# A change to a kernel

A Trainium2 kernel in raw Bass. Each change is traced through the code before it is run; then its result is given, and at the end why.

## The inputs

From the reference program:

~~~python
kernel_name = 'mk_recurrent_d1_jaxref_r8_1e2448'
~~~

The reference program's inputs, by name, type and shape:

~~~text
L0_attn_hidden_states: float32 [2, 512, 512]
L0_attn_in_proj_w: float32 [18560, 512]
L0_attn_conv_w: float32 [10240, 1, 4]
L0_attn_conv_b: float32 [10240]
L0_attn_dt_bias: float32 [128]
L0_attn_D: float32 [128]
L0_attn_norm_w: float32 [8192]
L0_attn_out_proj_w: float32 [512, 8192]
L0_ffn_w1: int32 [5504, 64]
L0_ffn_s1: float32 [11008]
L0_ffn_w2: int32 [5504, 64]
L0_ffn_s2: float32 [11008]
L0_ffn_w3: int32 [5504, 64]
L0_ffn_s3: float32 [11008]
~~~

## The kernel

This version passes the check below. Parts that the changes do not touch are left out, as marked.

~~~python
from contextlib import ExitStack
import concourse.bass as bass
from concourse import mybir
ALU = mybir.AluOpType
ACT = mybir.ActivationFunctionType
F32 = mybir.dt.float32
R32 = mybir.dt.float32r
I32 = mybir.dt.int32
P = 128
SEQS, SEQ, DIM = 2, 512, 512
KT = DIM // P
HEADS, HD = 128, 64
GROUPS, CHUNK = 8, 128
INTER = HEADS * HD
GCH = INTER // GROUPS
HALF = GCH // 2
GH = HEADS // GROUPS
NC = SEQ // CHUNK
TT = SEQS * SEQ // P
CONVS = GCH // P + 2
TILES = GCH // P
BODIES = SEQS * GROUPS
NQ = 4
Q_DT, Q_DEC, Q_CS, Q_CD = range(NQ)
EPS = 1e-5
DT_MIN, DT_MAX = 0.001, 100.0
# ... lines 27 to 32 stand in the diff
    def __init__(self, n, seq, group):
        self.n, self.seq, self.group = n, seq, group
    def plus(self, d):
        m = self.seq + d
        if m == self.seq:
            return self
        return Body(self.n + d, m % SEQS, self.group + m // SEQS if m // SEQS else self.group)
    def exists(self):
        return not isinstance(self.n, int) or 0 <= self.n < BODIES
    def is_number(self, n):
        return isinstance(self.n, int) and self.n == n
def at(body, k, d):
    k += d
    return body.plus(k // TILES), k % TILES
def wait(eng, sem, count):
    if isinstance(count, int) and count <= 0:
        return
    eng.wait_ge(sem, count)
FILL, DRAIN = Body(-1, 1, -1), Body(BODIES, 0, GROUPS)
def over_bodies(eng, step, ahead=None, begin=None, drain=None):
    for n in range(BODIES):
        for k in range(TILES):
# ... lines 55 to 63 left out
def group_exists(group):
    return not isinstance(group, int) or 0 <= group < GROUPS
# ... lines 66 to 79 left out
    for i, (a_hi, a_lo, b_hi, b_lo) in enumerate(terms):
        pe.matmul(dst, a_hi, b_hi, start=(i == 0), stop=False)
        pe.matmul(dst, a_hi, b_lo, start=False, stop=False)
        mm = pe.matmul(dst, a_lo, b_hi, start=False, stop=(i == len(terms) - 1))
    return mm
def by_head(ap):
    return ap.rearrange("p (c j d) -> p c j d", j=2, d=HD)
def per_token(hp, q, k, chunks):
    return (hp[:, q, k, :].rearrange("p (j c) -> p c j", j=2)[:, 0:chunks, :].unsqueeze(3)
            .broadcast_to((P, chunks, 2, HD)))
def build(nc, x, w_conv, w_gate, w_out, w_dt, conv_p, norm_p, head_p, consts, w1q, w1s, w3q, w3s,
          w2q, w2s, shifts, out):
    x_t = x.rearrange("b (t p) d -> (b t) p d", p=P)
    out_t = out.rearrange("b (t p) d -> (b t) p d", p=P)
    cs_d = nc.dram_tensor("cs_d", (SEQS, HEADS, SEQ), F32).ap()
    e_d = nc.dram_tensor("e_d", (SEQS, HEADS, SEQ), F32).ap()
    hp_d = nc.dram_tensor("hp_d", (SEQS, P, NQ, GROUPS, TILES, 2 * NC), F32).ap()
    mamba_d = nc.dram_tensor("mamba_d", (TT, P, DIM), F32).ap()
    with ExitStack() as ctx:
        def sem(name):
            return ctx.enter_context(nc.semaphore(name))
        def alloc(stack, name, shape, dt=F32):
            return stack.enter_context(nc.sbuf_tensor(name, [P] + shape, dt))
        ident = alloc(ctx, "ident", [P])
        mask = alloc(ctx, "mask", [P])
        xn_hi = alloc(ctx, "xn_hi", [KT, SEQS * SEQ], R32)
        xn_lo = alloc(ctx, "xn_lo", [KT, SEQS * SEQ], R32)
        main = ExitStack()
        conv_hi = [alloc(main, f"conv_hi{i}", [KT, P], R32) for i in range(3)]
        conv_lo = [alloc(main, f"conv_lo{i}", [KT, P], R32) for i in range(3)]
        raw_x = alloc(main, "raw_x", [2, DIM])
        raw_b = alloc(main, "raw_b", [DIM])
        raw_g = alloc(main, "raw_g", [DIM])
        raw_o = alloc(main, "raw_o", [DIM])
        z = alloc(main, "z", [3, SEQ])
        b_t = alloc(main, "b_t", [SEQ])
        cw_all = alloc(main, "cw_all", [GROUPS, CONVS, 5])
        gate_hi = [alloc(main, f"gate_hi{h}", [KT, HALF], R32) for h in range(2)]
        gate_lo = [alloc(main, f"gate_lo{h}", [KT, HALF], R32) for h in range(2)]
        c_t = alloc(main, "c_t", [2, SEQ])
        nw_all = alloc(main, "nw_all", [GROUPS, TILES])
        dc_all = alloc(main, "dc_all", [GROUPS, TILES])
        xt = alloc(main, "xt", [4, SEQ])
        gm = alloc(main, "gm", [NC, CHUNK])
        b_tok = alloc(main, "b_tok", [NC, P])
        gate = alloc(main, "gate", [4, SEQ])
        lm = [alloc(main, f"lm{i}", [2 * NC, CHUNK]) for i in range(3)]
        hp = [alloc(main, f"hp{h}", [NQ, TILES, 2 * NC]) for h in range(2)]
        rstd = alloc(main, "rstd", [NC])
        rstd_sum = alloc(main, "rstd_sum", [NC])
# ... lines 130 to 132 left out
        x_in = alloc(pre, "x_in", [TT, DIM])
        stage = alloc(pre, "stage", [NQ, GROUPS, TILES, 2 * NC])
        wdt_raw = alloc(pre, "wdt_raw", [KT, P])
        wdt_hi = alloc(pre, "wdt_hi", [KT, P], R32)
# ... lines 137 to 139 left out
        wdt_lo = alloc(pre, "wdt_lo", [KT, P], R32)
        heads = alloc(pre, "heads", [3])
        d_row = alloc(pre, "d_row", [P])
        pick = alloc(pre, "pick", [2, P // 2])
        bn = alloc(pre, "bn", [TT, 6])
        mv = alloc(pre, "mv", [TT, 2])
        ln_r = alloc(pre, "ln_r", [TT])
        ones = alloc(pre, "ones", [CHUNK])
        pre.close()
        wout_hi, wout_lo = [], []
        for h in range(2):
            wout_hi.append(alloc(main, f"wout_hi{h}", [4, DIM], R32))
            wout_lo.append(alloc(main, f"wout_lo{h}", [4, DIM], R32))
            if h == 0:
                acc = alloc(main, "acc", [TT, DIM])
        sq = alloc(main, "sq", [SEQ])
        sq_sum = alloc(main, "sq_sum", [SEQ])
        y_hi = alloc(main, "y_hi", [2, SEQ], R32)
        y_lo = alloc(main, "y_lo", [2, SEQ], R32)
        yt = alloc(main, "yt", [2, SEQ])
        ec = [alloc(main, f"ec{i}", [(NC - 1) * CHUNK]) for i in range(2)]
        xdt = alloc(main, "xdt", [NC * P])
# ... lines 162 to 171 stand in the diff
        w2_lo = alloc(ctx, "w2_lo", [MT + 1, DIM], R32)
        h_hi = alloc(ctx, "h_hi", [MT + 1, SEQS * SEQ], R32)
# ... lines 174 to 179 stand in the diff
        qt_bank = bank[4:8]
        x_in_s = [sem(f"x_in_s{i}") for i in range(TT)]
        ident_in = sem("ident_in")
        small_in = sem("small_in")
        wdt_in = sem("wdt_in")
        bn_done = sem("bn_done")
        lnr_done = sem("lnr_done")
        xn_done = sem("xn_done")
        xnt_done = sem("xnt_done")
        xnhi_done = sem("xnhi_done")
        xnlo_done = sem("xnlo_done")
        wdt_s = sem("wdt_s")
        wdtlo_s = sem("wdtlo_s")
        dtp_done = sem("dtp_done")
        pick_done = sem("pick_done")
        dmm_done = sem("dmm_done")
        dc_done = sem("dc_done")
        pa = sem("pa")
        pd = sem("pd")
        qt_tr = sem("qt_tr")
        qt_ev = sem("qt_ev")
        cs_out = [sem(f"cs_out{b}") for b in range(SEQS)]
# ... lines 202 to 211 left out
        ec_in = [sem(f"ec_in{i}") for i in range(2)]
        whi_x, whi_b, whi_g, whi_o = sem("whi_x"), sem("whi_b"), sem("whi_g"), sem("whi_o")
        ws_o = sem("ws_o")
        wlo_x, wlo_b, wlo_g, wlo_o = sem("wlo_x"), sem("wlo_b"), sem("wlo_g"), sem("wlo_o")
        xp_done, bp_done = sem("xp_done"), sem("bp_done")
        tap0_x, tap0_b = sem("tap0_x"), sem("tap0_b")
        taps_x, taps_b = sem("taps_x"), sem("taps_b")
        xs_done, bs_done = sem("xs_done"), sem("bs_done")
        gate_done = sem("gate_done")
        gev_done = sem("gev_done")
        gs_done = sem("gs_done")
        gm_mm, gm_done = sem("gm_mm"), sem("gm_done")
        bt_mm, bt_done = sem("bt_mm"), sem("bt_done")
        ss_mm, rs_done, rv_done = sem("ss_mm"), sem("rs_done"), sem("rv_done")
        tx_done = sem("tx_done")
        xdt_done, xw_done = sem("xdt_done"), sem("xw_done")
        min_done, exp_done, sc_done = sem("min_done"), sem("exp_done"), sem("sc_done")
        yd_done, yo_done = sem("yd_done"), sem("yo_done")
        st_mm, st0_done, st1_done, st_done = sem("st_mm"), sem("st0_done"), sem("st1_done"), sem("st_done")
        y1_done, t0_done, add_done, yg_done = sem("y1_done"), sem("t0_done"), sem("add_done"), sem("yg_done")
        hi_done, lo_done, sq_done, sqa_done = sem("hi_done"), sem("lo_done"), sem("sq_done"), sem("sqa_done")
        o_done = sem("o_done")
# ... lines 234 to 240 stand in the diff
        fhi_done = [sem(f"fhi_done{i}") for i in range(3)]
        flo_done = [sem(f"flo_done{i}") for i in range(3)]
        up_done = sem("up_done")
        fs_done = sem("fs_done")
        fm_done = sem("fm_done")
        hhi_done = sem("hhi_done")
        hlo_done = sem("hlo_done")
        dn_done = sem("dn_done")
        g_done = sem("g_done")
        r1_done = sem("r1_done")
        r2_done = sem("r2_done")
        s_in = [sem(f"s_in{i}") for i in range(2)]
        o_out = [sem(f"o_out{i}") for i in range(2)]
        def sums(body):
            return ps_x if body.is_number(BODIES - 1) else ps_g
        block = ctx.enter_context(nc.Block())
        N_SOFT = 3
        N_EXPS = NC + 1
        N_CUM = 4 + NC
        def z_bc(body, i):
            return xt[:, 3, :] if body.n == 0 and i == 1 else z[:, 2, :]
        def wait_hp(eng, body):
# ... lines 263 to 266 left out
        def store_out(sp, t):
            sp.wait_ge(r2_done, t + 1)
            sp.dma_start(out_t[t], fh[:, t % 2, :]).then_inc(o_out[t % 2], 16)
        @block.sync
        def _(sp):
            for t in range(NC):
                sp.dma_start(x_in[:, t, :], x_t[t]).then_inc(x_in_s[t], 16)
# ... lines 274 to 319 left out
                    sp.dma_start(mamba_d[0:NC].rearrange("t p d -> p t d"), acc[:, 0:NC, :]).then_inc(mamba_out, 16)
            def load_x(kx):
                wait(sp, wlo_x, kx - 1)
                sp.dma_start(raw_x[:, kx % 2, :], w_conv[0, X_POS[kx]]).then_inc(rawx_in[kx % 2], 16)
            def load_gate(pos):
                wait(sp, wlo_g, pos)
                sp.dma_start(raw_g[:, :], w_gate[0, pos]).then_inc(rawg_in, 16)
            sp.dma_start(raw_b[:, :], w_conv[0, BC_POS[0]]).then_inc(rawb_in, 16)
            load_x(0)
            load_gate(0)
            for t in range(NC, TT):
                sp.dma_start(x_in[:, t, :], x_t[t]).then_inc(x_in_s[t], 16)
            load_x(1)
            sp.wait_ge(wlo_b, 1)
            sp.dma_start(raw_b[:, :], w_conv[0, BC_POS[1]]).then_inc(rawb_in, 16)
            load_gate(1)
            load_gate(2)
            load_x(2)
            load_rows(FILL, 5)
            load_gate(3)
            load_x(3)
            load_rows(FILL, 6)
# ... lines 342 to 370 stand in the diff
            for t in range(TT):
                if t == 0:
                    sp.wait_ge(hlo_done, 2 * (MT + 1))
                    sp.wait_ge(mamba_out, 16 * SEQS)
# ... lines 375 to 381 stand in the diff
            for k in range(2):
                sp.wait_ge(o_out[k], 16 * TT // 2)
        @block.tensor
        def _(pe):
            def fp32_chunks(dst, lhs, rhs, chunks):
                for c in chunks:
                    mm = pe.matmul(dst[:, c * P:(c + 1) * P], lhs(c), rhs(c), start=True, stop=True)
                return mm
            def project_bc(bd, i):
                pe.wait_ge(wlo_b, 2 * bd.n + i + 1)
                t = slice(bd.seq * SEQ, (bd.seq + 1) * SEQ)
                split_mm(pe, ps_g[:, :], [
                    (conv_hi[2][:, q, :], conv_lo[2][:, q, :], xn_hi[:, q, t], xn_lo[:, q, t])
                    for q in range(KT)]).then_inc(bp_done, 1)
            def y_off(body, k):
                n = TILES * body.n + k
                pv, kp = at(body, k, -1)
                if pv.exists():
                    pe.wait_ge(st_done, n)
                    pe.wait_ge(y1_done, n)
                    fp32_chunks(ps_y, lambda c: state[:, c - 1, :], lambda c: c_t[:, pv.seq, c * P:(c + 1) * P],
                                range(1, NC)).then_inc(yo_done, 1)
            def conv(body, k):
                bd, kx = at(body, k, 3)
                if bd.exists():
# ... lines 407 to 410 left out
                    split_mm(pe, ps_a[:, :], [
                        (conv_hi[kx % 2][:, q, :], conv_lo[kx % 2][:, q, :], xn_hi[:, q, t], xn_lo[:, q, t])
                        for q in range(KT)]).then_inc(xp_done, 1)
# ... lines 414 to 430 left out
            def gate_mm(body, k):
                nx = body.plus(1)
                bd, kg = at(body, k, 2)
                if bd.exists():
# ... lines 435 to 449 left out
                    split_mm(pe, ps_g[:, :], [
                        (gate_hi[kg // 4][:, q, o], gate_lo[kg // 4][:, q, o], xn_hi[:, q, t], xn_lo[:, q, t])
                        for q in range(KT)]).then_inc(gate_done, 1)
# ... lines 453 to 535 left out
            def turn(t):
                pe.wait_ge(xn_done, t + 1)
                wait(pe, xnlo_done, t - 3)
                for k in range(KT):
                    mm = pe.transpose(bank[4 + t % 4][:, k * P:(k + 1) * P], x_in[:, t, k * P:(k + 1) * P], ident[:, :])
                mm.then_inc(xnt_done, 1)
            def steps_dt(b, dst):
                pe.wait_ge(xnhi_done, NC * (b + 1))
                pe.wait_ge(xnlo_done, NC * (b + 1))
                split_mm(pe, dst[:, :], [
                    (wdt_hi[:, k, :], wdt_lo[:, k, :], xn_hi[:, k, b * SEQ:(b + 1) * SEQ],
                     xn_lo[:, k, b * SEQ:(b + 1) * SEQ]) for k in range(KT)]).then_inc(dtp_done, 1)
# ... lines 548 to 579 left out
            def up(m, k, rows, b, i, last=1):
                t = slice(b * SEQ, (b + 1) * SEQ)
                pe.wait_ge(flo_done[i], m + 1)
                wait(pe, fm_done, 2 * m - 2 + b)
                mm = split_mm(pe, bank[4 * k + 2 * b + i][0:rows, :], [
                    (up_hi[i][k][:, kk, 0:rows], up_lo[i][k][:, kk, 0:rows], xn_hi[:, kk, t], xn_lo[:, kk, t])
                    for kk in range(KT)])
# ... lines 587 to 597 left out
            def tile(m, k, rows):
                for b in range(SEQS):
                    for i in range(2):
                        up(m, k, rows, b, i)
            over_tiles(pe, tile)
            rows = [P] * MT + [MREST]
            for t in range(TT):
                if t == 0:
                    pe.wait_ge(hlo_done, 2 * MT)
                    pe.wait_ge(flo_done[2], MT)
                wait(pe, g_done, t - 3)
                for m, r in enumerate(rows):
                    if t == 0 and m == MT:
                        pe.wait_ge(hlo_done, 2 * (MT + 1))
                        pe.wait_ge(flo_done[2], MT + 1)
                    o = slice(t * P, (t + 1) * P)
                    for i, (a, b) in enumerate(((h_hi, w2_hi), (h_hi, w2_lo), (h_lo, w2_hi))):
                        mm = pe.matmul(bank[4 + t % 4][:, :], a[0:r, m, o], b[0:r, m, :],
                                       start=(m == 0 and i == 0), stop=(m == MT and i == 2))
                mm.then_inc(dn_done, 1)
        @block.scalar
        def _(act):
            def round_x(body, k):
                bd, kx = at(body, k, 4)
                if bd.exists():
# ... lines 623 to 625 left out
                    act.activation(conv_hi[kx % 2][:, :, :], raw_x[:, kx % 2, :].rearrange("p (k j) -> p k j", k=KT),
                                   ACT.Copy).then_inc(whi_x, 1)
# ... lines 628 to 637 left out
            def round_bc(body, k):
                for bd, i in bc_piece(body, k):
                    act.wait_ge(rawb_in, 16 * (2 * bd.n + i + 1))
                    wait(act, bp_done, 2 * bd.n + i)
                    act.activation(conv_hi[2][:, :, :], raw_b[:, :].rearrange("p (k j) -> p k j", k=KT),
                                   ACT.Copy).then_inc(whi_b, 1)
            def round_gate(body, k):
                for group, pos in gate_piece(body, k):
                    act.wait_ge(rawg_in, 16 * (8 * group + pos + 1))
                    wait(act, gate_done, 2 * TILES * (group - 1) + TILES + (4 if pos < 4 else 8))
                    act.activation(gate_hi[pos // 4][:, pos % 4, :], raw_g[:, :], ACT.Copy).then_inc(whi_g, 1)
            def round_out(body, k):
                for group, pos in out_piece(body, k):
# ... lines 651 to 660 left out
                    act.activation(raw_o[:, :], raw_o[:, :], ACT.Copy, scale=nw_all[:, group, pos:pos + 1]
                                   ).then_inc(ws_o, 1)
                    act.wait_ge(ws_o, TILES * group + pos + 1)
                    act.activation(wout_hi[pos // 4][:, pos % 4, :], raw_o[:, :], ACT.Copy).then_inc(whi_o, 1)
# ... lines 665 to 690 left out
            def gate_raw(body, k):
                bd, kg = at(body, k, 2)
                if bd.exists():
# ... lines 694 to 696 left out
                    act.activation(gate[:, kg % 4, :], ps_g[:, :], ACT.Copy).then_inc(gev_done, 1)
# ... lines 698 to 729 left out
            def work_b(body, k):
# ... lines 731 to 735 left out
                if pv.exists():
                    act.wait_ge(yg_done, n)
                    wait(act, o_done, n - 2)
                    act.activation(y_hi[:, kp % 2, :], yt[:, kp % 2, :], ACT.Copy).then_inc(hi_done, 1)
# ... lines 740 to 758 left out
            def round_xn(b):
                for t in range(NC * b, NC * b + NC):
                    act.wait_ge(xnt_done, t + 1)
                    act.activation(xn_hi[:, :, t * P:(t + 1) * P],
                                   bank[4 + t % 4][:, :].rearrange("p (k j) -> p k j", k=KT), ACT.Copy
# ... lines 764 to 788 left out
            def first_hp():
                for q in range(NQ):
                    act.wait_ge(qt_tr, q + 1)
                    act.activation(hp[0][:, q, :, :].rearrange("p k (j c) -> p c k j", c=NC),
                                   qt_bank[q][:, :].rearrange("p (c g k j) -> p g c k j", c=NC, g=GROUPS, j=2)[:, 0],
                                   ACT.Copy, scale=-1.0 if q == Q_CS else 1.0).then_inc(hp0_ev, 1)
# ... lines 795 to 801 left out
            act.activation(wdt_hi[:, :, :], wdt_raw[:, :, :], ACT.Copy).then_inc(wdt_s, 1)
# ... lines 803 to 816 left out
            silu_x(Body(0, 0, 0), 0)
            silu_bc(Body(0, 0, 0), 0)
            silu_bc(Body(0, 0, 0), 1)
            gate_raw(FILL, 6)
            silu_x(Body(0, 0, 0), 1)
            work_a(FILL, 7)
            raw_x_conv(FILL, 7)
            round_x(FILL, 7)
            soft_exp(1, ps_y)
            gate_raw(FILL, 7)
            soft_ln(1)
            def begin(k):
                if k == 1:
                    decays(1)
            def send_hp(k):
                for b in range(SEQS):
                    if k == b + 1:
                        act.wait_ge(qt_ev, NQ * (b + 1))
                        act.dma_start(hp_d[b], stage[:, :, :, :, :]).then_inc(hp_out, 16)
            def step(body, k):
                work_a(body, k)
                weights(body, k)
# ... lines 839 to 867 stand in the diff
                    wait(act, fm_done, 2 * m + b - 1)
                    act.activation(fa[0:rows, b, :], bank[4 * k + 2 * b][0:rows, :], ACT.Silu).then_inc(fs_done, 1)
            def hidden(m, k, rows):
                for b in range(SEQS):
                    act.wait_ge(fm_done, 2 * m + b + 1)
                    act.activation(h_hi[0:rows, m, b * SEQ:(b + 1) * SEQ], fh[0:rows, b, :],
                                   ACT.Copy).then_inc(hhi_done, 1)
            staggered(act, unpack, hidden, silus_up)
            for t in range(TT):
                act.wait_ge(dn_done, t + 1)
                if t == 0:
                    act.wait_ge(hlo_done, 2 * (MT + 1))
                wait(act, o_out[t % 2], 16 * (t // 2))
                act.activation(fh[:, t % 2, :], bank[4 + t % 4][:, :], ACT.Silu).then_inc(g_done, 1)
        @block.vector
        def _(dve):
            def taps(bd, pos, dst, src, ready, done, i):
                dve.wait_ge(ready, i + 1)
                for d in range(1, 4):
                    if d > 1:
                        dve.wait_ge(done, 3 * i + d - 1)
                    dve.scalar_tensor_tensor(dst[:, d:SEQ], src[:, 0:SEQ - d], cw_all[:, bd.group, pos, 3 - d:4 - d],
                                             dst[:, d:SEQ], ALU.mult, ALU.add).then_inc(done, 1)
            def mask_gm(body, k):
                n = TILES * body.n + k
                nx = body.plus(1)
                if k == 7 and nx.exists():
                    dve.wait_ge(gm_mm, nx.n + 1)
                    wait(dve, sc_done, n + 1)
                    dve.tensor_tensor(gm[:, :, :], ps_g[:, :].rearrange("p (c l) -> p c l", c=NC),
                                      mask[:, :].unsqueeze(1).broadcast_to((P, NC, CHUNK)), ALU.mult
                                      ).then_inc(gm_done, 1)
            def smallest(body, k):
                bd, kr = at(body, k, 2)
                if bd.exists():
# ... lines 903 to 906 left out
                    dve.scalar_tensor_tensor(lm[m % 3][:, :, :],
                                             hp[bd.seq][:, Q_CS, kr, :].unsqueeze(2).broadcast_to((P, 2 * NC, CHUNK)),
                                             -1.0, lm[m % 3][:, :, :], ALU.mult, ALU.min).then_inc(min_done, 1)
            def scores(body, k):
                bd, k1 = at(body, k, 1)
                if bd.exists():
# ... lines 913 to 917 left out
                    dve.scalar_tensor_tensor(lm_c, lm_c, 1.0, gm[:, :, :].rearrange("p c l -> p (c l)").unsqueeze(1)
                                             .broadcast_to((P, 2, SEQ)), ALU.mult, ALU.mult).then_inc(sc_done, 1)
            def step(body, k):
# ... lines 921 to 924 left out
                if k == 1 and before.exists():
                    dve.wait_ge(ss_mm, before.n + 1)
                    wait(dve, rv_done, before.n)
                    dve.tensor_scalar(rstd_sum[:, :], sums(before)[:, 0:NC], EPS, None, ALU.add).then_inc(rs_done, 1)
                if body.exists():
# ... lines 930 to 933 left out
                    dve.tensor_tensor(by_head(xdt[:, :]), by_head(ps_x[:, :]),
                                      per_token(hp[body.seq], Q_DT, k, NC), ALU.mult).then_inc(xdt_done, 1)
                    wait(dve, st_mm, n)
                    dve.tensor_tensor(by_head(xw[:, :]), by_head(ps_x[:, 0:(NC - 1) * P]),
                                      per_token(hp[body.seq], Q_DEC, k, NC - 1), ALU.mult).then_inc(xw_done, 1)
                if pv.exists():
                    dve.wait_ge(yo_done, n)
                    dve.wait_ge(ec_in[kp % 2], 32 * (TILES // 2 * pv.n + kp // 2 + 1))
                    dve.tensor_tensor(ec[kp % 2][:, :], ps_y[:, P:NC * P], ec[kp % 2][:, :], ALU.mult
# ... lines 943 to 953 left out
                if k == 2 and before.exists():
# ... lines 955 to 958 left out
                    for c in range(NC):
                        t = NC * before.seq + c
                        dve.scalar_tensor_tensor(acc[:, t, :], ps_o[c][:, :], rstd[:, c:c + 1], acc[:, t, :],
                                                 ALU.mult, ALU.add).then_inc(acc_done, 1)
# ... lines 963 to 966 left out
                if body.exists():
# ... lines 968 to 970 left out
                    dve.scalar_tensor_tensor(yt[:, k % 2, :], xt[:, k % 4, :], dc_all[:, body.group, k:k + 1], ps_y[:, :],
                                             ALU.mult, ALU.add).then_inc(y1_done, 1)
                if body.exists():
# ... lines 974 to 976 left out
                    for c in range(1, NC - 1):
                        dve.wait_ge((st0_done, st1_done)[c - 1], n + 1 if c == 1 else 2 * n + 2)
                        for j in range(2):
                            o = slice(HD * j, HD * j + HD)
                            ins = dve.scalar_tensor_tensor(
                                state[:, c, o], state[:, c - 1, o], hp[body.seq][:, Q_CD, k, NC * j + c:NC * j + c + 1],
                                ps_x[:, c * P + HD * j:c * P + HD * j + HD], ALU.mult, ALU.add)
# ... lines 984 to 1000 left out
            def norm(b):
                dve.wait_ge(lnr_done, 2 * b + 2)
                for t in range(NC * b, NC * b + NC):
                    dve.tensor_scalar(x_in[:, t, :], x_in[:, t, :], mv[:, t, 0:1], ln_r[:, t:t + 1], ALU.subtract,
                                      ALU.mult).then_inc(xn_done, 1)
            def low_xn(b):
                for t in range(NC * b, NC * b + NC):
                    dve.wait_ge(xnhi_done, t + 1)
                    o = slice(t * P, (t + 1) * P)
                    dve.tensor_tensor(xn_lo[:, :, o], bank[4 + t % 4][:, :].rearrange("p (k j) -> p k j", k=KT),
                                      xn_hi[:, :, o].bitcast(F32), ALU.subtract).then_inc(xnlo_done, 1)
            def relu_dt(b, src):
                dve.wait_ge(pa, (N_SOFT + N_EXPS) * b + 1)
                dve.tensor_scalar(qt[Q_DT][:, half[b], :].rearrange("p c l -> p (c l)"), src[:, :],
                                  heads[:, 0:1], 0.0, ALU.add, ALU.max).then_inc(pd, 1)
            def cumulate(b):
# ... lines 1017 to 1019 left out
                dve.tensor_tensor(qt[Q_DT][:, half[b], :], qt[Q_DT][:, half[b], :], ecs[:, half[b], :],
                                  ALU.add).then_inc(pd, 1)
# ... lines 1022 to 1025 left out
                dve.tensor_scalar(qt[Q_CD][:, half[b], :], qt[Q_DT][:, half[b], :], heads[:, 2:3], None,
                                  ALU.mult).then_inc(pd, 1)
                dve.wait_ge(pd, n_pd + 3)
                for c in range(NC * b, NC * b + NC):
                    dve.tensor_tensor_scan(qt[Q_CS][:, c, :], ones[:, :], qt[Q_CD][:, c, :], 0.0, ALU.mult,
                                           ALU.add).then_inc(pd, 1)
            def weigh(b):
                dve.wait_ge(pa, (N_SOFT + N_EXPS) * (b + 1))
                dve.wait_ge(pd, (N_CUM + 2) * b + N_CUM)
                dve.tensor_tensor(qt[Q_DEC][:, half[b], :], qt[Q_DEC][:, half[b], :], qt[Q_DT][:, half[b], :],
                                  ALU.mult).then_inc(pd, 1)
                dve.tensor_copy(qt[Q_CD][:, half[b], :],
                                ecs[:, half[b], CHUNK - 1:CHUNK].broadcast_to((P, NC, CHUNK))).then_inc(pd, 1)
            def stage_hp(b):
                if b:
                    dve.wait_ge(hp_out, 16 * b)
                for q in range(NQ):
# ... lines 1043 to 1047 left out
                    if q == Q_CS:
                        dve.tensor_scalar(dst, src, -1.0, None, ALU.mult).then_inc(qt_ev, 1)
# ... lines 1050 to 1070 left out
            cumulate(0)
            taps(first, BC_POS[0], z_bc(first, 0), ps_g, tap0_b, taps_b, 0)
            taps(first, X_POS[0], z[:, 0, :], ps_a, tap0_x, taps_x, 0)
            weigh(0)
            low_xn(1)
            taps(first, BC_POS[1], z_bc(first, 1), ps_g, tap0_b, taps_b, 1)
            dve.wait_ge(dmm_done, 1)
            for j in range(2):
                o = slice(HD * j, HD * j + HD)
                dve.tensor_copy(dc_all[o, :, :], ps_x[o, o].rearrange("p (g k) -> p g k", g=GROUPS)
                                ).then_inc(dc_done, 1)
            dve.wait_ge(dc_done, 2)
            taps(first, X_POS[1], z[:, 1, :], ps_a, tap0_x, taps_x, 1)
            smallest(FILL, 6)
            stage_hp(0)
            mask_gm(FILL, 7)
            scores(FILL, 7)
            smallest(FILL, 7)
            taps(first, X_POS[2], z[:, 0, :], ps_a, tap0_x, taps_x, 2)
            relu_dt(1, ps_y)
            def begin(k):
                if k == 1:
# ... lines 1093 to 1128 stand in the diff
                    wait(dve, hlo_done, 2 * m + b - 1)
                    dve.tensor_tensor(fh[0:rows, b, :], bank[4 * k + 2 * b + 1][0:rows, :], fa[0:rows, b, :],
                                      ALU.mult).then_inc(fm_done, 1)
            staggered(dve, unpack, hidden)
            for t in range(TT):
                dve.wait_ge(g_done, t + 1)
# ... lines 1135 to 1141 stand in the diff
            pool.memset(neg_half[:, :], -0.5).then_inc(init_p, 1)
            pool.memset(one[:, :], 1.0).then_inc(init_p, 1)
            def deviation(b):
                t = slice(NC * b, NC * b + NC)
                pool.wait_ge(bn_done, 2 * NC * (b + 1))
                pool.tensor_scalar(ln_r[:, t], mv[:, t, 1], EPS, None, ALU.add).then_inc(lnr_done, 1)
                if b == 0:
                    pool.wait_ge(init_p, 1)
                pool.wait_ge(lnr_done, 2 * b + 1)
                pool.tensor_tensor(ln_r[:, t], ln_r[:, t], neg_half[:, t], ALU.pow).then_inc(lnr_done, 1)
            def low_x(kx):
                pool.wait_ge(whi_x, kx + 1)
                pool.tensor_tensor(conv_lo[kx % 2][:, :, :], raw_x[:, kx % 2, :].rearrange("p (k j) -> p k j", k=KT),
                                   conv_hi[kx % 2][:, :, :].bitcast(F32), ALU.subtract).then_inc(wlo_x, 1)
            def low_bc(i):
                pool.wait_ge(whi_b, i + 1)
                pool.tensor_tensor(conv_lo[2][:, :, :], raw_b[:, :].rearrange("p (k j) -> p k j", k=KT),
                                   conv_hi[2][:, :, :].bitcast(F32), ALU.subtract).then_inc(wlo_b, 1)
            def split_gate(pos):
                pool.wait_ge(rawg_in, 16 * (pos + 1))
                pool.tensor_copy(gate_hi[pos // 4][:, pos % 4, :], raw_g[:, :]).then_inc(whi_g, 1)
                pool.wait_ge(whi_g, pos + 1)
                pool.tensor_tensor(gate_lo[pos // 4][:, pos % 4, :], raw_g[:, :],
                                   gate_hi[pos // 4][:, pos % 4, :].bitcast(F32), ALU.subtract).then_inc(wlo_g, 1)
            def step(body, k):
# ... lines 1167 to 1173 left out
                if pv.exists():
                    pool.wait_ge(t0_done, n)
                    pool.wait_ge(y1_done, n)
                    pool.tensor_tensor(yt[:, kp % 2, P:SEQ], yt[:, kp % 2, P:SEQ], ec[kp % 2][:, :], ALU.add
# ... lines 1178 to 1180 left out
                    pool.tensor_tensor(yt[:, kp % 2, :], yt[:, kp % 2, :], gate[:, kp % 4, :], ALU.mult
                                       ).then_inc(yg_done, 1)
                bd, kx = at(body, k, 4)
                if bd.exists():
                    pool.wait_ge(whi_x, TILES * bd.n + kx + 1)
                    pool.tensor_tensor(conv_lo[kx % 2][:, :, :],
                                       raw_x[:, kx % 2, :].rearrange("p (k j) -> p k j", k=KT),
                                       conv_hi[kx % 2][:, :, :].bitcast(F32), ALU.subtract).then_inc(wlo_x, 1)
                for bd, i in bc_piece(body, k):
                    pool.wait_ge(whi_b, 2 * bd.n + i + 1)
                    pool.tensor_tensor(conv_lo[2][:, :, :], raw_b[:, :].rearrange("p (k j) -> p k j", k=KT),
# ... lines 1192 to 1200 left out
                if pv.exists() and kp > 0:
                    pool.wait_ge(sq_done, n)
                    wait(pool, sqa_done, (TILES - 1) * pv.n + kp - 1)
                    pool.tensor_tensor(sq_sum[:, :], sq_sum[:, :], sq[:, :], ALU.add).then_inc(sqa_done, 1)
                if pv.exists():
                    pool.wait_ge(hi_done, n)
                    wait(pool, o_done, n - 2)
                    pool.tensor_tensor(y_lo[:, kp % 2, :], yt[:, kp % 2, :], y_hi[:, kp % 2, :].bitcast(F32),
                                       ALU.subtract).then_inc(lo_done, 1)
                if k == 6 and body.is_number(0):
                    pool.wait_ge(hp_out, 16 * SEQS)
                    pool.wait_ge(qt_tr, NQ * SEQS)
                    pool.memset(acc[:, :, :], 0.0).then_inc(zero_done, 1)
            deviation(0)
            low_bc(0)
            low_x(0)
            deviation(1)
            split_gate(0)
            low_x(1)
            low_bc(1)
            split_gate(1)
            split_gate(2)
            split_gate(3)
            low_x(2)
# ... lines 1225 to 1248 stand in the diff
                    t = slice(b * SEQ, (b + 1) * SEQ)
                    pool.wait_ge(hhi_done, 2 * m + b + 1)
# ... lines 1251 to 1256 stand in the diff
    with eng.Fori(1, MT // 2) as i:
        for k in range(2):
            tile(i * 2 + k, k, P)
    tile(MT, MT % 2, MREST)
UP, DOWN = (0, 1), (2,)
def staggered(eng, unpack, hidden, early=None):
    if early:
        early(0, 0, P)
# ... lines 1265 to 1283 stand in the diff
    import concourse.bacc as bacc
    from concourse.bass_utils import run_bass_kernel_spmd as run
    a = {k[3:]: np.asarray(v) for k, v in inputs.items()}
    keep = np.ascontiguousarray
    wt = a["attn_in_proj_w"].T
    g_w = wt[:, 0:INTER]
    x_w = wt[:, INTER:2 * INTER].reshape(DIM, GROUPS, 8, P)
    b_w = wt[:, 2 * INTER:2 * INTER + GROUPS * P].reshape(DIM, GROUPS, 1, P)
    c_w = wt[:, 2 * INTER + GROUPS * P:2 * INTER + 2 * GROUPS * P].reshape(DIM, GROUPS, 1, P)
    def conv_order(x, b, c, axis):
        parts = np.split(x, 8, axis)
        return np.concatenate([parts[0], b, parts[1], c] + parts[2:], axis)
    w_conv = conv_order(x_w, b_w, c_w, 2).reshape(KT, P, GROUPS, CONVS, P).transpose(2, 3, 1, 0, 4)
    w_gate = g_w.reshape(KT, P, GROUPS, 2, HALF).transpose(2, 3, 0, 1, 4)
    w_out = a["attn_out_proj_w"].T.reshape(GROUPS, 8, P, DIM)
    w_dt = wt[:, 2 * INTER + 2 * GROUPS * P:].reshape(KT, P, HEADS).transpose(1, 0, 2)
    cwb = np.concatenate([a["attn_conv_w"][:, 0, :], a["attn_conv_b"][:, None]], 1)
    cx = cwb[0:INTER].reshape(GROUPS, 8, P, 5)
    cb = cwb[INTER:INTER + GROUPS * P].reshape(GROUPS, 1, P, 5)
    cc = cwb[INTER + GROUPS * P:].reshape(GROUPS, 1, P, 5)
    conv_p = conv_order(cx, cb, cc, 1).transpose(2, 0, 1, 3)
    norm_p = a["attn_norm_w"].reshape(GROUPS, 8, P).transpose(2, 0, 1)
# ... lines 1306 to 1308 left out
    def up(w, s):
        q = w.reshape(HIDDEN, KT, 64).transpose(2, 1, 0)
        sc = s.reshape(HIDDEN, KT, 2).transpose(2, 1, 0)
        return (np.broadcast_to(q[None], (2, 64, KT, HIDDEN)).reshape(P, KT, HIDDEN),
                np.broadcast_to(sc[:, None], (2, 64, KT, HIDDEN)).reshape(P, KT, HIDDEN))
    w1q, w1s = up(a["ffn_w1"], a["ffn_s1"])
    w3q, w3s = up(a["ffn_w3"], a["ffn_s3"])
    rows = a["ffn_w2"].shape[0]
    w2q = np.broadcast_to(a["ffn_w2"][:, None], (rows, 2, 64)).reshape(DIM, HIDDEN).T
    w2s = np.broadcast_to(a["ffn_s2"][:, None], (2 * rows, 64)).reshape(DIM, HIDDEN).T
    low = (np.arange(P)[:, None] + HIDDEN * np.arange(DIM)[None, :]) // 64 % 2
    shifts = np.stack([np.where(low, 28, 0), np.where(low, 28, 4)]).astype(np.int32)
    ins = dict(x=a["attn_hidden_states"], w_conv=w_conv.reshape(GROUPS, CONVS, P, DIM),
               w_gate=w_gate.reshape(GROUPS, 8, P, DIM), w_out=w_out, w_dt=w_dt, conv_p=conv_p, norm_p=norm_p,
               head_p=head_p, consts=consts, w1q=w1q, w1s=w1s, w3q=w3q, w3s=w3s, w2q=w2q, w2s=w2s, shifts=shifts)
# ... lines 1324 to 1328 left out
    args["out"] = nc.dram_tensor("out_dram", (SEQS, SEQ, DIM), F32, kind="ExternalOutput").ap()
    build(nc, **args)
    return run(nc, [arrays], core_ids=[0]).results[0]["out_dram"]
~~~

## The check

Each version is built for the chip and then run in the instruction-level simulator with its race detector on. The run must end, and the outputs must be finite and agree with the reference within bounds. A version can fail by a data race, a semaphore race, a deadlock, NaN or inf, wrong values, a read of memory that it has not written, or a refusal by the build. The simulator fills memory that was never written with NaN and refuses most reads of bytes that still belong to an earlier tile.

## Change 1, to the kernel above

~~~diff
--- before.py
+++ after.py
@@ -27,6 +27,8 @@
 HIDDEN = 1376
 MT = HIDDEN // P
 MREST = HIDDEN - MT * P
+SH = 4
+Q_BUFS = (2, 1, 1)
 X_POS = [0, 2, 4, 5, 6, 7, 8, 9]
 BC_POS = [1, 3]
 class Body:
@@ -162,10 +164,8 @@
         xw = alloc(main, "xw", [(NC - 1) * P])
         state = alloc(main, "state", [NC - 1, P])
         main.close()
-        q_raw = [alloc(ctx, f"q_raw{i}", [DIM], I32) for i in range(3)]
-        q_s = [alloc(ctx, f"q_s{i}", [DIM]) for i in range(3)]
-        shl = alloc(ctx, "shl", [DIM], I32)
-        shr = alloc(ctx, "shr", [DIM], I32)
+        q_raw = [[alloc(ctx, f"q_raw{i}{k}", [DIM], I32) for k in range(Q_BUFS[i])] for i in range(3)]
+        q_s = [[alloc(ctx, f"q_s{i}{k}", [DIM]) for k in range(Q_BUFS[i])] for i in range(3)]
         up_hi = [[alloc(ctx, f"up_hi{i}{k}", [KT, P], R32) for k in range(2)] for i in range(2)]
         up_lo = [[alloc(ctx, f"up_lo{i}{k}", [KT, P], R32) for k in range(2)] for i in range(2)]
         w2_hi = alloc(ctx, "w2_hi", [MT + 1, DIM], R32)
@@ -174,6 +174,7 @@
         h_lo = alloc(ctx, "h_lo", [MT + 1, SEQS * SEQ], R32)
         fa = alloc(ctx, "fa", [2, DIM])
         fh = alloc(ctx, "fh", [2, DIM])
+        sh = alloc(ctx, "sh", [2, SH], I32)
         bank = [ctx.enter_context(nc.psum_tensor(f"bank{i}", [P, 512], F32)) for i in range(8)]
         ps_a, ps_g, ps_x, ps_y = bank[0:4]
         ps_o = bank[4:8]
@@ -234,7 +235,7 @@
         zero_done = sem("zero_done")
         acc_done = sem("acc_done")
         mamba_out = sem("mamba_out")
-        q_in = [sem(f"q_in{i}") for i in range(3)]
+        q_in = [[sem(f"q_in{i}{k}") for k in range(Q_BUFS[i])] for i in range(3)]
         sh_in = sem("sh_in")
         nib_done = [sem(f"nib_done{i}") for i in range(3)]
         val_done = [sem(f"val_done{i}") for i in range(3)]
@@ -342,29 +343,30 @@
             load_gate(4)
             load_gate(5)
             step(FILL, 7)
-            def load_up(m, m_rows):
+            def load_up(m, k, m_rows):
                 for i, (wq, ws) in enumerate(((w1q, w1s), (w3q, w3s))):
-                    wait(sp, flo_done[i], m)
-                    v = [t[:, :].rearrange("p (k j) -> p k j", k=KT)[:, :, 0:m_rows] for t in (q_raw[i], q_s[i])]
-                    sp.dma_start(v[0], wq[:, :, bass.ds(m * P, m_rows)]).then_inc(q_in[i], 16)
-                    sp.dma_start(v[1], ws[:, :, bass.ds(m * P, m_rows)]).then_inc(q_in[i], 16)
+                    kb = k % Q_BUFS[i]
+                    wait(sp, flo_done[i], m + 1 - Q_BUFS[i])
+                    v = [up_cols(t, m_rows) for t in (q_raw[i][kb], q_s[i][kb])]
+                    sp.dma_start(v[0], wq[:, :, bass.ds(m * P, m_rows)]).then_inc(q_in[i][kb], 16)
+                    sp.dma_start(v[1], ws[:, :, bass.ds(m * P, m_rows)]).then_inc(q_in[i][kb], 16)
             def load_down(m, m_rows):
                 wait(sp, flo_done[2], m)
-                sp.dma_start(q_raw[2][0:m_rows, :], w2q[bass.ds(m * P, m_rows), :]).then_inc(q_in[2], 16)
-                sp.dma_start(q_s[2][0:m_rows, :], w2s[bass.ds(m * P, m_rows), :]).then_inc(q_in[2], 16)
+                sp.dma_start(q_raw[2][0][0:m_rows, :], w2q[bass.ds(m * P, m_rows), :]).then_inc(q_in[2][0], 16)
+                sp.dma_start(q_s[2][0][0:m_rows, :], w2s[bass.ds(m * P, m_rows), :]).then_inc(q_in[2][0], 16)
             def ahead(s):
                 if s == 4:
                     sp.wait_ge(xp_done, TILES * BODIES)
-                    load_up(0, P)
+                    sp.dma_start(sh[:, :, :], shifts[:, :, 0:SH].rearrange("s p c -> p s c")).then_inc(sh_in, 16)
+                    load_up(0, 0, P)
+                if s == 5:
+                    load_up(1, 1, P)
                     load_down(0, P)
-                    sp.dma_start(shl[:, :], shifts[0]).then_inc(sh_in, 16)
-                    sp.dma_start(shr[:, :], shifts[1]).then_inc(sh_in, 16)
             over_bodies(sp, step, ahead)
-            load_up(1, P)
             sp.wait_ge(acc_done, NC * BODIES)
             sp.dma_start(mamba_d[NC:TT].rearrange("t p d -> p t d"), acc[:, NC:TT, :]).then_inc(mamba_out, 16)
             def load_q(m, k, rows):
-                load_up(m, rows)
+                load_up(m, k, rows)
                 load_down(m - 1, P)
             over_tiles(sp, load_q, 2)
             load_down(MT, MREST)
@@ -375,7 +377,7 @@
                 wait(sp, r2_done, t - 1)
                 wait(sp, o_out[t % 2], 16 * (t // 2))
                 sp.dma_start(fa[:, t % 2, :], mamba_d[t]).then_inc(s_in[t % 2], 16)
-                sp.dma_start(q_s[t % 2][:, :], x_t[t]).then_inc(s_in[t % 2], 16)
+                sp.dma_start(q_s[t % 2][0][:, :], x_t[t]).then_inc(s_in[t % 2], 16)
                 if t:
                     store_out(sp, t - 1)
             store_out(sp, TT - 1)
@@ -839,29 +841,29 @@
                 if body.n == 0:
                     send_hp(k)
                 work_b(body, k)
-            def unpack(m, k, rows, parts):
+            def unpack(m, k, h, rows, parts):
                 for i in parts:
                     act.wait_ge(val_done[i], m + 1)
                     if i < 2:
                         wait(act, up_done, 2 * m - 2)
                         act.activation(up_hi[i][k][:, :, 0:rows],
-                                       q_s[i][:, :].rearrange("p (k j) -> p k j", k=KT)[:, :, 0:rows],
+                                       up_cols(q_s[i][k % Q_BUFS[i]], rows),
                                        ACT.Copy).then_inc(fhi_done[i], 1)
                     else:
-                        act.activation(w2_hi[0:rows, m, :], q_s[i][0:rows, :], ACT.Copy).then_inc(fhi_done[i], 1)
+                        act.activation(w2_hi[0:rows, m, :], q_s[i][0][0:rows, :], ACT.Copy).then_inc(fhi_done[i], 1)
             def ahead(s):
                 if s == 5:
                     act.wait_ge(bs_done, 2 * BODIES)
                     act.wait_ge(wlo_g, 8 * GROUPS)
                     act.wait_ge(wlo_o, TILES * GROUPS)
                 if s in (5, 6):
-                    unpack(0, 0, P, UP[s - 5:s - 4])
+                    unpack(0, 0, 0, P, UP[s - 5:s - 4])
             def drain(k):
                 if k == 1:
-                    unpack(1, 1, P, UP)
+                    unpack(1, 1, 0, P, UP)
             over_bodies(act, step, ahead, begin, drain=drain)
             act.wait_ge(acc_done, NC * BODIES)
-            unpack(0, 0, P, DOWN)
+            unpack(0, 0, 0, P, DOWN)
             def silus_up(m, k, rows):
                 for b in range(SEQS):
                     act.wait_ge(up_done, 2 * m + b + 1)
@@ -1093,36 +1095,35 @@
                     cumulate(1)
                 if k == 2:
                     stage_hp(1)
-            def unpack(m, k, rows, parts):
+            def unpack(m, k, h, rows, parts):
                 for i in parts:
-                    dve.wait_ge(q_in[i], 32 * (m + 1))
+                    if isinstance(m, int) and m == 0:
+                        dve.wait_ge(sh_in, 16)
                     if i < 2:
-                        cols = [t[:, :].rearrange("p (k j) -> p k j", k=KT)[:, :, 0:rows] for t in (q_raw[i], q_s[i])]
-                        dve.tensor_scalar(cols[0][0:64], cols[0][0:64], 4, None,
+                        kb = k % Q_BUFS[i]
+                        dve.wait_ge(q_in[i][kb], 32 * (h + 1) if Q_BUFS[i] > 1 else 32 * (m + 1))
+                        q, sc = up_cols(q_raw[i][kb], rows), up_cols(q_s[i][k % Q_BUFS[i]], rows)
+                        dve.tensor_scalar(q, q, sh[:, 0, 0:1], sh[:, 1, 0:1], ALU.logical_shift_left,
                                           ALU.arith_shift_right).then_inc(nib_done[i], 1)
-                        dve.tensor_scalar(cols[0][64:128], cols[0][64:128], 28, 28, ALU.logical_shift_left,
-                                          ALU.arith_shift_right).then_inc(nib_done[i], 1)
+                        dve.wait_ge(nib_done[i], m + 1)
+                        dve.scalar_tensor_tensor(sc, q, 1.0, sc, ALU.mult, ALU.mult).then_inc(val_done[i], 1)
                     else:
-                        cols = [q_raw[i][0:rows, :], q_s[i][0:rows, :]]
-                        if isinstance(m, int) and m == 0:
-                            dve.wait_ge(sh_in, 32)
-                        dve.tensor_tensor(cols[0], cols[0], shl[0:rows, :], ALU.logical_shift_left).then_inc(nib_done[i], 1)
-                        dve.wait_ge(nib_done[i], 2 * m + 1)
-                        dve.tensor_tensor(cols[0], cols[0], shr[0:rows, :], ALU.arith_shift_right).then_inc(nib_done[i], 1)
-                for i in parts:
-                    cols = ([t[:, :].rearrange("p (k j) -> p k j", k=KT)[:, :, 0:rows] for t in (q_raw[i], q_s[i])]
-                            if i < 2 else [q_raw[i][0:rows, :], q_s[i][0:rows, :]])
-                    dve.wait_ge(nib_done[i], 2 * m + 2)
-                    dve.scalar_tensor_tensor(cols[1], cols[0], 1.0, cols[1], ALU.mult, ALU.mult
-                                             ).then_inc(val_done[i], 1)
+                        dve.wait_ge(q_in[i][0], 32 * (m + 1))
+                        for c in range(SH):
+                            q = q_raw[i][0][0:rows, :].rearrange("p (j c) -> p c j", c=SH)[:, c, :]
+                            dve.tensor_scalar(q, q, sh[0:rows, 0, c:c + 1], sh[0:rows, 1, c:c + 1],
+                                              ALU.logical_shift_left, ALU.arith_shift_right).then_inc(nib_done[i], 1)
+                        dve.wait_ge(nib_done[i], SH * m + SH)
+                        dve.scalar_tensor_tensor(q_s[i][0][0:rows, :], q_raw[i][0][0:rows, :], 1.0,
+                                                 q_s[i][0][0:rows, :], ALU.mult, ALU.mult).then_inc(val_done[i], 1)
             def ahead(s):
                 if s in (5, 6):
-                    unpack(0, 0, P, UP[s - 5:s - 4])
+                    unpack(0, 0, 0, P, UP[s - 5:s - 4])
             def drain(k):
                 if k == 1:
-                    unpack(1, 1, P, UP)
+                    unpack(1, 1, 0, P, UP)
             over_bodies(dve, step, ahead, begin, drain=drain)
-            unpack(0, 0, P, DOWN)
+            unpack(0, 0, 0, P, DOWN)
             def hidden(m, k, rows):
                 for b in range(SEQS):
                     dve.wait_ge(fs_done, 2 * m + b + 1)
@@ -1135,7 +1136,7 @@
                 dve.wait_ge(s_in[t % 2], 32 * (t // 2 + 1))
                 dve.tensor_tensor(fh[:, t % 2, :], fh[:, t % 2, :], fa[:, t % 2, :], ALU.mult).then_inc(r1_done, 1)
                 dve.wait_ge(r1_done, t + 1)
-                dve.scalar_tensor_tensor(fh[:, t % 2, :], fh[:, t % 2, :], 1.0, q_s[t % 2][:, :], ALU.mult, ALU.add
+                dve.scalar_tensor_tensor(fh[:, t % 2, :], fh[:, t % 2, :], 1.0, q_s[t % 2][0][:, :], ALU.mult, ALU.add
                                          ).then_inc(r2_done, 1)
         @block.gpsimd
         def _(pool):
@@ -1225,24 +1226,23 @@
             split_gate(4)
             low_x(3)
             split_gate(5)
-            def unpack(m, k, rows, parts):
+            def unpack(m, k, h, rows, parts):
                 for i in parts:
                     pool.wait_ge(fhi_done[i], m + 1)
                     if i < 2:
-                        v = q_s[i][:, :].rearrange("p (k j) -> p k j", k=KT)[:, :, 0:rows]
-                        pool.tensor_tensor(up_lo[i][k][:, :, 0:rows], v, up_hi[i][k][:, :, 0:rows].bitcast(F32),
+                        pool.tensor_tensor(up_lo[i][k][:, :, 0:rows], up_cols(q_s[i][k % Q_BUFS[i]], rows), up_hi[i][k][:, :, 0:rows].bitcast(F32),
                                            ALU.subtract).then_inc(flo_done[i], 1)
                     else:
-                        pool.tensor_tensor(w2_lo[0:rows, m, :], q_s[i][0:rows, :], w2_hi[0:rows, m, :].bitcast(F32),
+                        pool.tensor_tensor(w2_lo[0:rows, m, :], q_s[i][0][0:rows, :], w2_hi[0:rows, m, :].bitcast(F32),
                                            ALU.subtract).then_inc(flo_done[i], 1)
             def ahead(s):
                 if s in (5, 6):
-                    unpack(0, 0, P, UP[s - 5:s - 4])
+                    unpack(0, 0, 0, P, UP[s - 5:s - 4])
             def drain(k):
                 if k == 2:
-                    unpack(1, 1, P, UP)
+                    unpack(1, 1, 0, P, UP)
             over_bodies(pool, step, ahead, drain=drain)
-            unpack(0, 0, P, DOWN)
+            unpack(0, 0, 0, P, DOWN)
             pool.wait_ge(mamba_out, 16 * SEQS)
             def hidden(m, k, rows):
                 for b in range(SEQS):
@@ -1251,6 +1251,8 @@
                     pool.tensor_tensor(h_lo[0:rows, m, t], fh[0:rows, b, :], h_hi[0:rows, m, t].bitcast(F32),
                                        ALU.subtract).then_inc(hlo_done, 1)
             staggered(pool, unpack, hidden)
+def up_cols(t, rows):
+    return t[:, :].rearrange("p (k j) -> p k j", k=KT)[:, :, 0:rows]
 def over_tiles(eng, tile, first=1):
     if first == 1:
         tile(1, 1, P)
@@ -1265,19 +1267,19 @@
     hidden(0, 0, P)
     with eng.Fori(1, MT // 2) as i:
         for k in range(2):
-            unpack(i * 2 + k, k, P, UP)
+            unpack(i * 2 + k, k, i, P, UP)
             if early:
                 early(i * 2 + (k - 1), 1 - k, P)
-            unpack(i * 2 + (k - 1), 1 - k, P, DOWN)
+            unpack(i * 2 + (k - 1), 1 - k, i, P, DOWN)
             hidden(i * 2 + (k - 1), 1 - k, P)
-    unpack(MT, MT % 2, MREST, UP)
+    unpack(MT, MT % 2, MT // 2, MREST, UP)
     if early:
         early(MT - 1, (MT - 1) % 2, P)
-    unpack(MT - 1, (MT - 1) % 2, P, DOWN)
+    unpack(MT - 1, (MT - 1) % 2, 0, P, DOWN)
     hidden(MT - 1, (MT - 1) % 2, P)
     if early:
         early(MT, MT % 2, MREST)
-    unpack(MT, MT % 2, MREST, DOWN)
+    unpack(MT, MT % 2, 0, MREST, DOWN)
     hidden(MT, MT % 2, MREST)
 def kernel(**inputs):
     import numpy as np
~~~

### Trace

1. The diff, in order.
 - Constants: adds SH = 4 and Q_BUFS = (2, 1, 1).
 - Allocation: `q_raw` and `q_s` become four tiles each (index 0 doubled), and `shl`, `shr` go.
 - Allocation: `sh` [2, 4] int32 is placed after `fh`.
 - Semaphores: `q_in` is split per buffer.
 - sync: `load_up` takes k and waits for `m + 1 - Q_BUFS[i]`. At s == 4 the `sh` DMA and `load_up(0)` go out; at s == 5, `load_up(1)` and `load_down(0)`.
 - scalar: `unpack` gets h and the indexed buffers.
 - vector: one `tensor_scalar` with pointer shifts for the up weights, four strided ones for w2, and waits on `q_in[i][kb]` and `sh_in`.
 - gpsimd: `unpack` gets h and the indexed buffers.
 - Helpers: `up_cols`, and `staggered` passes h.

2. Layout of the weight buffers, in bytes per partition from the end of `xn_lo`.
 - `main` holds `conv_hi` 0-6144, `conv_lo` 6144-12288, `raw_x` 12288-16384, `raw_b` to 18432, `raw_g` to 20480, `raw_o` to 22528, `z` to 28672 and `b_t` to 30720.
 - The old set after `main.close()` was eight tiles of 2048 (three, three, `shl`, `shr`), ending at 16384. The new set is 4 + 4 tiles, also ending at 16384.
 - So `up_hi` and everything behind it keep their addresses. The new quantised buffers lie only on `conv_hi`, `conv_lo` and `raw_x`.
 - `sp.wait_ge(xp_done, TILES * BODIES)` still precedes their loads, and the last x projection is the last reader of those x buffers. This part closes.

3. Semaphore counts for the up weights.
 - Buffer 0 of i = 0 carries tiles 0, 2, 4, ..., 10, and buffer 1 carries 1, 3, ..., 9.
 - m = 0, h = 0: 32 on `q_in[0][0]`. m = 1, h = 0: 32 on `q_in[0][1]`. In the loop with i = 1, m = 2 and m = 3 need 64 on their own buffers. With i = 4, m = 8 and 9 need 160. m = 10 has h = MT // 2 = 5, so 192, and six pairs give 192.
 - i = 1 uses 32 * (m + 1). Tile 10 needs 352, the eleventh pair.
 - Reuse: loading m = 2 into buffer 0 waits for `flo_done[0]` >= 1, the last reader of tile 0.
 - All counts match.

4. Nibble arithmetic.
 - Are the pointer shifts legal? The Trainium skill's page on DVE scalar operands says that in bit-vector mode a 4-byte pointer scalar reaches the lane as raw bits, and both scalars here share int32.
 - Column 0 of `shifts` has `low` = p // 64 % 2, because the column term is 1376 * 0. This gives (0, 28) for high and (28, 4) for low in the notation of the arrays: `shifts[0]` is 28 or 0, and `shifts[1]` is 28 or 4.
 - The old up code used left shift 28, right shift 28 on partitions 64-127 and a right shift of 4 on 0-63. With `low` true on 64-127, left and right are both 28; otherwise they are 0 and 4. That matches.
 - For w2, does the pattern repeat every four columns? 4 * 1376 = 5504 = 43 * 128, so it does, and the tile step m * 128 leaves it unchanged. `nib_done[2]` rises by 4 per tile, and 4m + 4 matches.

5. Could sync stop in `ahead(5)`? `load_up(1, 1, P)` waits for `flo_done[1]` >= 1, which gpsimd posts in its `ahead(6)`. Vector in step 6 needs `ec_in` for tile 5. The `ec` loads and the order of `ahead` against `step` stand in omitted lines (55 to 63, 274 to 319), so a cycle is neither shown nor excluded.

6. Where does `sh` lie?
 - After 16384: `up_hi` and `up_lo` are 8192 each, to 32768. `w2_hi` is 11 * 512 * 4 = 22528, to 55296, and `w2_lo` ends at 77824. `h_hi` is 45056, to 122880, and `h_lo` ends at 167936. `fa` ends at 172032 and `fh` at 176128.
 - So `sh` is 176128-176160. With 33792 in front the top of this set is 209952, against about 208 KiB usable.

7. What of `main` is at 176128?
 - `cw_all` is 1600, to 32320. The gate tiles are 32768, to 65088. `c_t` ends at 69184, `nw_all` and `dc_all` at 69696, `xt` at 77888, `gm` at 79936, `b_tok` at 81984, `gate` at 90176, `lm` at 102464 and `hp` at 104512. The two rstd tiles end near 104544.
 - Lines 130 to 132 are omitted. They must create `pre`, and probably hold the small `neg_half` and `one`.
 - After `pre.close()`: wout and `acc` are 49152, to about 153.7 thousand. `sq` and `sq_sum` add 4096, `y_hi`, `y_lo` and `yt` 12288, and `ec` 3072, to about 173150-173250. `xdt` then runs to about 175200-175300, `xw` to about 176740-176830, and `state` follows.
 - The 32 bytes of `sh` thus fall inside `xw`. A few hundred more omitted bytes would move them within `xw`, and around 2 KiB would put them in `xdt`. Both are live scratch of every tile.

8. Who orders the `sh` DMA against that scratch?
 - It is issued at s == 4 after `xp_done` >= 128. By `at(body, k, 3)` the last projection stands in tensor's step 4 of the last body, while tensor still has to read `xw` for tiles 4, 5, 6 and 7.
 - Vector writes it with `dve.tensor_tensor(by_head(xw[:, :]), ...)` after `wait(dve, st_mm, n)`, and never looks at `sh_in` except in `unpack`.
 - The DMA has no wait on `st_mm` or `xw_done` for the remaining tiles, so its write is unordered with tensor's reads of `xw` in steps 4 and 5 and with vector's write in step 5.
 - The old `shl` and `shr` lay on `raw_x`, which the `xp_done` wait did protect.

9. Would the values survive anyway? Vector reads `sh` in `ahead(5)`, `ahead(6)` and the drain, but rewrites `xw` at k = 6 and 7. The later shift amounts would be bits of floats, so the result would be wrong as well.

10. Ranking. The unordered `sh` DMA on bytes of `xw` starts at s == 4 of the last body. It comes ahead of the possible stall at s == 5 and of the wrong shifts, which reach an output only at the end. With the race detector on, the forecast is a data race on SBUF between the load of `sh` and the per-tile scratch; counts, reuse and arithmetic elsewhere hold.

Verdict before the run: it fails with a data race (chance of passing: 6 in 100).

### Result

The version failed with a data race.

~~~text
RaceCondition: Single-core race (core 0)
WRITE(sh) without proper synchronization with prior op READ(xw) which is PE instruction #7420, but this WRITE is only synchronized with PE instructions through #7418. The current op is SDMA packets on HWDGE queue of SP (qSPDynamicHW) engines 0,1,2,3,4,5,6,7,8,9,10,11,12,13,14,15 (#692 on engine 0).
Prior Instruction I-10900 :  PE Matmult out=[dt.float32@bank2_set+128:[[512, 128], [1, 128]]] in=[dt.float32@xw_set+128:[[384, 128], [1, 128]], dt.float32@b_tok_set+128:[[512, 128], [1, 128]]] start_tensor_calc=True stop_tensor_calc=True tile_size=(128, 128) tile_position=(0, 0) 
Current Instruction I-1282 :  SP DMACopy wait:S[xp_done]>=128 out=[dt.int32@sh_set:[[8, 128], [4, 2], [1, 4]]] in=[dt.int32@shifts_dram_set:[[512, 128], [65536, 2], [1, 4]]] queue=qSPDynamicHW mode=Copy oob_is_err=True cce_op=AluOpType.bypass single_packet=False ant_dge_precooked=True  update:S[sh_in]+=16
~~~

## Trying a fix

Steps 7 and 8 found it: WRITE(sh), I-1282, carries only `S[xp_done]>=128` and is synchronized only with PE instructions through #7418, while the xw read I-10900 is PE #7420. A repair needs bytes for `sh` that no `main` tile uses; then no extra wait delays the load.

~~~diff
--- before.py
+++ after.py
@@ -107,4 +107,5 @@
         xn_hi = alloc(ctx, "xn_hi", [KT, SEQS * SEQ], R32)
         xn_lo = alloc(ctx, "xn_lo", [KT, SEQS * SEQ], R32)
+        sh = alloc(ctx, "sh", [2, SH], I32)
         main = ExitStack()
         conv_hi = [alloc(main, f"conv_hi{i}", [KT, P], R32) for i in range(3)]
@@ -175,5 +176,4 @@
         fa = alloc(ctx, "fa", [2, DIM])
         fh = alloc(ctx, "fh", [2, DIM])
-        sh = alloc(ctx, "sh", [2, SH], I32)
         bank = [ctx.enter_context(nc.psum_tensor(f"bank{i}", [P, 512], F32)) for i in range(8)]
         ps_a, ps_g, ps_x, ps_y = bank[0:4]
~~~

Allocated before `main`, `sh` shares bytes with no tile, so neither its load nor its values can meet `xw`. Everything behind moves by the same 32 bytes, which keeps all other overlaps. The printed `main` tiles then end near 212096 of about 212,800, so the omitted lines 130 to 132 likely fit. What remains is the possible stall of step 5, which the race may have hidden, since the `ec` loads and the order within `over_bodies` are not printed. Chance of passing: 82 in 100.

The patched version passed the check.

The pass confirms that `sh` placed before `main` closes the race, that the added bytes fit, and that the stall which the forecast feared does not occur. It tests the move as a whole; the patched version was not run on a chip. The patch cures the fault, adds no wait and gives up nothing of the change but the tile's place. The forecast's guess about lines 130 to 132 stays a guess about their contents. The word "needs" in the text before the patch is too strict: bytes of a `main` tile whose last use the load already waits for, as those of `raw_x` were for `shl` and `shr`, would be safe too.

## Why change 1 failed

The rule comes from the message: a write must be ordered after earlier reads of the bytes it reuses. Before the change, `shl` and `shr` lay on `raw_x`, whose last use the projection wait covers.

A chip would be harmed: the overlap is physical, and the code gives no wait between that DMA and the matmul. Vector's later `xw` writes would also overwrite the shift amounts (not run).

The trace in hindsight. The forecast of a data race was right. Steps 6 to 8 decided it. Step 4 has one false phrase: "(0, 28) for high and (28, 4) for low". The (left, right) pairs are (28, 28) on partitions 64-127 and (0, 4) on 0-63, as its later sentence states. Step 5's possible stall rested on left-out lines; the patched version keeps those waits and passed, so no deadlock is there. Step 7 guessed the omitted tiles' size, and the message confirms `xw`. Step 9's overwritten shifts were not run; the patched version lacks that overlap. The pass also supports the counts of step 3 and the shift arithmetic of step 4. Step 2 is wrong that the last x projection is the last reader of all the buffers it lists: `conv_hi[2]` and `conv_lo[2]` are read by `project_bc`, and `raw_x` by the splits on scalar and gpsimd. Its conclusion stands, since the patched version keeps that wait over the same overlaps and passed.

To carry over. When a tile is allocated after a closed stack and loaded before that stack's work ends, compute which old tile lies under it and check that the load is ordered after that tile's last readers and writers; a wait that covers only a neighbour's is not enough.
